# A change to a kernel

A Trainium2 kernel in raw Bass. Each change is traced through the code before it is run; then its result is given, and at the end why.

## The inputs

The reference program's inputs, by name, type and shape:

~~~text
x: float32 [8, 512, 256]
ctx_1024: float32 [8, 64, 256]
condB_tau: float32 [8]
fside_BxS2_0: float32 [8, 64]
condB_pt: float32 [8]
_lenS2: int32 [8]
L0_xcond_Wq: float32 [256, 256]
L0_xcond_bq: float32 [256]
L0_xcond_Wk: float32 [256, 256]
L0_xcond_bk: float32 [256]
L0_xcond_Wv: float32 [256, 256]
L0_xcond_bv: float32 [256]
L0_xcond_Wo: float32 [256, 256]
L0_xcond_bo: float32 [256]
L0_ffn_gate_w: float32 [256, 8]
L0_ffn_w1: float32 [8, 256, 512]
L0_ffn_b1: float32 [8, 512]
L0_ffn_ln1_g: float32 [8, 512]
L0_ffn_ln1_b: float32 [8, 512]
L0_ffn_w2: float32 [8, 512, 256]
L0_ffn_b2: float32 [8, 256]
L0_ffn_ln_g: float32 [256]
L0_ffn_ln_b: float32 [256]
L1_xcond_Wq: float32 [256, 256]
L1_xcond_bq: float32 [256]
L1_xcond_Wk: float32 [256, 256]
L1_xcond_bk: float32 [256]
L1_xcond_Wv: float32 [256, 256]
L1_xcond_bv: float32 [256]
L1_xcond_Wo: float32 [256, 256]
L1_xcond_bo: float32 [256]
L1_ffn_W1: float32 [256, 1024]
L1_ffn_b1: float32 [1024]
L1_ffn_quantum_phases: float32 [1024]
L1_ffn_quantum_weights_real: float32 [1024]
L1_ffn_quantum_weights_imag: float32 [1024]
L1_ffn_W2: float32 [1024, 256]
L1_ffn_b2: float32 [256]
L2_xcond_W_a: float32 [256, 256]
L2_xcond_W_c: float32 [256, 512]
L2_ffn_router_w: float32 [8, 256]
L2_ffn_w1: float32 [8, 1024, 256]
L2_ffn_b1: float32 [8, 1024]
L2_ffn_w2: float32 [8, 256, 1024]
L2_ffn_b2: float32 [8, 256]
L3_xcond_Wq: float32 [256, 256]
L3_xcond_bq: float32 [256]
L3_xcond_Wk: float32 [256, 256]
L3_xcond_bk: float32 [256]
L3_xcond_Wv: float32 [256, 256]
L3_xcond_bv: float32 [256]
L3_xcond_Wo: float32 [256, 256]
L3_xcond_bo: float32 [256]
L3_ffn_w_gate: float32 [1024, 256]
L3_ffn_w_up: float32 [1024, 256]
L3_ffn_w_down: float32 [256, 1024]
~~~

## The kernel

This version passes the check below. Parts that the changes do not touch are left out, as marked.

~~~python
from contextlib import ExitStack
import numpy as np
import concourse.bass as bass
from concourse import mybir
F32 = mybir.dt.float32
BF16 = mybir.dt.bfloat16
I32 = mybir.dt.int32
U32 = mybir.dt.uint32
ALU = mybir.AluOpType
ACT = mybir.ActivationFunctionType
AX = mybir.AxisListType
P = 128
NB, SEQ, D = 8, 512, 256
TPB = SEQ // P
NT = NB * TPB
DC = D // P
S = 64
H, DK = 16, 16
HPC = H // DC
GROUPS, GP = 2, P // 2
HPG = GP // DK
GW = HPG * S
DSPLIT = 3
VW = DK + 1
# ... lines 25 to 33 left out
C_SPLIT = C_HM + HPG
C_L = C_SPLIT + DSPLIT
C_P = C_L + S
# ... lines 37 to 47 left out
def constants():
# ... lines 49 to 53 left out
    c[:, C_HM:C_HM + HPG] = p[:, None] % GP // DK == np.arange(HPG)[None, :]
    c[:, C_SPLIT:C_SPLIT + DSPLIT] = p[:, None] % GP == np.arange(DSPLIT)[None, :]
    c[:, C_L:C_L + S] = np.arange(S)
    c[:, C_P] = p % S
# ... lines 58 to 67 left out
def wait_pos(eng, sem, value):
    if not (isinstance(value, int) and value <= 0):
        eng.wait_ge(sem, value)
# ... lines 71 to 85 left out
class Core:
    def __init__(self, nc, ctx, a):
        self.nc, self.a = nc, a
        self.stale = []
        sem = lambda n: ctx.enter_context(nc.semaphore(n))
# ... lines 91 to 94 left out
        self.psum = ctx.enter_context(nc.psum_tensor("psum", [P, 8 * BANK], F32))
        sb = lambda n, s, d=F32: ctx.enter_context(nc.sbuf_tensor(n, s, d))
# ... lines 97 to 106 left out
        self.delta = sb("delta", [P, NB * S], BF16)
# ... lines 108 to 120 left out
        self.ident = self.cst[:, C_ID:C_ID + P]
    def xt(self, n):
        return self.x[:, bass.ds(n * D, D)]
    def set_route(self, room):
        at = NB * P
        self.lgT = room[:, 0:at].rearrange("p (b q) -> p b q", b=NB)
        both = room[:, at:at + NT * E + E].bitcast(BF16)
        self.earlier = [both[:, i * (NT * E + E):i * (NT * E + E) + NT * E] for i in range(2)]
        self.same = [both[:, i * (NT * E + E) + NT * E:(i + 1) * (NT * E + E)] for i in range(2)]
        at += NT * E + E
        self.gate = room[:, at:at + DC * GQ].rearrange("p (c e) -> p c e", c=DC)
BANK = 512
def scoped(k):
    nc, taken = k.nc, [0]
    ctx = ExitStack()
    sb = lambda n, s, d=F32: ctx.enter_context(nc.sbuf_tensor(n, s, d))
    def ps(name, shape, dtype=F32):
        size = int(np.prod(shape[1:]))
        words = size // (2 if dtype == BF16 else 1)
        at, taken[0] = taken[0], taken[0] + -(-words // BANK)
        assert taken[0] <= 8, name
        ap = k.psum[:, at * BANK:at * BANK + words]
# ... lines 143 to 145 left out
    def sem(name):
        handle = ctx.enter_context(nc.semaphore(name))
        k.stale.append(handle)
        return handle
    return ctx, sb, ps, sem
def clear_stale(k, pool, own):
    numbers = sorted({s.num for s in k.stale} - {s.num for s in own})
    k.stale = list(own)
# ... lines 154 to 163 left out
    ctx, sb, ps, sem = scoped(k)
# ... lines 165 to 187 left out
class Norm:
    def __init__(self, k, sem, name, shift=None):
# ... lines 190 to 193 left out
    def statistics(self, dve, n, at=None):
        at = self.k.xt(n) if at is None else at
        dve.bn_stats(self.k.stats[:, bass.ds(n, 1), :], at).then_inc(self.taken, 1)
# ... lines 197 to 252 left out
class Arrival:
# ... lines 254 to 259 left out
    def rows(self, j, n):
# ... lines 261 to 268 left out
    def add(self, dve, b):
        k = self.k
        for n in range(b * TPB, (b + 1) * TPB):
            self.landed(dve, n)
            for j, added in enumerate((self.part, self.whole)):
                dve.scalar_tensor_tensor(k.xt(n), self.rows(j, n), k.wt[j][:, n:n + 1], k.xt(n),
                                         ALU.mult, ALU.add).then_inc(added, 1)
                dve.wait_ge(added, n + 1)
    def scale_first(self, act, n):
        k, got = self.k, self.rows(0, n)
        self.landed(act, n)
        act.activation(got, got, ACT.Copy, scale=k.wt[0][:, n:n + 1]).then_inc(self.scaled, 1)
    def add_first(self, pool, n):
        k = self.k
        pool.wait_ge(self.scaled, n - 2 * TPB + 1)
        pool.tensor_tensor(k.xt(n), k.xt(n), self.rows(0, n), ALU.add).then_inc(self.part, 1)
    def add_second(self, dve, n):
# ... lines 286 to 288 left out
        dve.scalar_tensor_tensor(k.xt(n), self.rows(1, n), k.wt[1][:, n:n + 1], k.xt(n),
# ... lines 290 to 297 left out
def load_attention(eng, k, L, names="qkvo"):
    for c in names:
        eng.dma_start(k.att_w[c][:, :, :], k.a[f"L{L}_xcond_W{c}"]).then_inc(k.att_in, 16)
# ... lines 301 to 312 stand in the diff
        cx = sb(nm + "cx", [P, NB, DC, S])
        z = sb(nm + "z", [P, TPB, D])
# ... lines 315 to 323 stand in the diff
        mx = sb(nm + "mx", [P, H])
        rec = sb(nm + "rec", [P, DC * 2 * P])
        oT = [sb(f"{nm}oT{s}", [P, DC, 2, P]) for s in range(2)]
        sc_all = ps(nm + "sc", [P, GROUPS * W])
        sc_b = [sc_all[:, g * W:(g + 1) * W] for g in range(GROUPS)]
        tr_b = [ps(f"{nm}tr{c}", [P, SLOTS, P]) for c in range(2)]
        val_b, sum_b = ps(nm + "val", [P, DC * 2 * P]), ps(nm + "sum", [P, DC * 2 * P])
        out_b, pr_b = ps(nm + "out", [P, 512]), ps(nm + "pr", [P, 512])
        last_b = [out_b, sc_b[0], sc_b[1]]
        rows = lambda c: tr_b[c].rearrange("p s q -> p (s q)")
        k.att_loads += ATT_LOADS
        cx_in = [sem(f"{nm}cx_in{b}") for b in range(NB)]
# ... lines 336 to 341 stand in the diff
        y_ps, x_added = sem(nm + "y_ps"), sem(nm + "x_added")
        split, d_in = sem(nm + "split"), sem(nm + "d_in")
        loading, k.loading = k.loading, False
        arrival = Arrival(k, sb, sem, nm + "ar_", shift) if k.arriving == 2 else None
        normed = NormedArrival(k, sb, sem, nm + "ar_", shift) if k.arriving == 0 else None
        k.arriving = None
        coming = arrival or normed
# ... lines 349 to 355 left out
        if ternary:
            ternary.signals(sem, nm + "f3_")
# ... lines 358 to 365 stand in the diff
                for b in range(NB):
                    if loading and b:
                        load_x(sp, k, b)
                    if coming and b < (2 if arrival else 3):
                        coming.fetch(sp, b)
                    sp.dma_start(cx[:, b, :, :], a["ctxT"][b]).then_inc(cx_in[b], 16)
# ... lines 372 to 376 left out
                if coming:
                    for b in range(2 if arrival else 3, NB):
                        coming.fetch(sp, b)
                if router:
                    for r in range(AHEAD):
                        router.store(sp, r)
# ... lines 383 to 392 stand in the diff
                if ternary:
                    ternary.constants(pool)
                if router:
                    router.clear_gate(pool)
                def add_bias(b):
                    pool.wait_ge(z_done, b + 1)
                    xs = k.x[:, b * (TPB * D):(b + 1) * (TPB * D)].rearrange("p (t d) -> p t d", t=TPB)
                    pool.tensor_tensor(xs, xs, bo[:, None, :].to_broadcast([P, TPB, D]), ALU.add).then_inc(xb_done, 1)
# ... lines 401 to 405 left out
                elif in_norm:
# ... lines 407 to 415 left out
                if arrival:
                    for t in range(TPB):
                        arrival.add_first(pool, 2 * TPB + t)
                for b in range(NB):
                    if arrival:
                        if b + 1 < NB:
                            add_bias(b + 1)
                        if b + 3 < NB:
                            for t in range(2):
                                arrival.add_first(pool, (b + 3) * TPB + t)
# ... lines 426 to 442 left out
                    if arrival and b + 3 < NB:
                        for t in range(2, TPB):
                            arrival.add_first(pool, (b + 3) * TPB + t)
# ... lines 446 to 457 left out
            @block.tensor
            def _(pe):
# ... lines 460 to 493 stand in the diff
                    for rows, bank in zip(groups, sc_b):
                        pe.matmul(bank.rearrange("p (r l) -> p r l", r=DC * HPG), k.ones[rows, :],
                                  dl[s][rows, None, :].to_broadcast([GP, DC * HPG, S]),
                                  start=True, stop=False, skip_group_check=True)
# ... lines 498 to 504 stand in the diff
                def values(b, s, u):
                    wait_pos(pe, o_norm, 2 * b + u)
                    if u == 0:
                        pe.wait_ge(v_done, b + 1)
                    for c in range(DC):
                        for bank, own in ((val_b, True), (sum_b, False)):
# ... lines 511 to 517 stand in the diff
                    mm.then_inc(o_ps, 1)
                def project(n, pairs, t, bank=out_b):
                    pe.wait_ge(o_norm, pairs)
                    if bank is out_b:
                        wait_pos(pe, x_added, n)
                    for c in range(DC):
                        mm = pe.matmul(bank[:, 0:D], oT[t // 2][:, c, t % 2, :], w["o"][:, c, :],
                                       start=(c == 0), stop=(c == DC - 1))
                    if router and n >= TPB + 1 and bank is out_b:
                        mm = router.turn(pe, n - TPB - 1, out_b[:, D:2 * D])
                    mm.then_inc(y_ps, 1)
                def step(b, s):
                    for t in range(TPB):
# ... lines 531 to 533 left out
                        elif b + 1 < NB:
                            pe.wait_ge(drained, DRAINS * b + 2 * DRAINS)
                            pe.wait_ge(k_done, b + 2)
                            scores(n + 1, 1 - s, 0)
                        if t == 1 and b + 1 < NB:
# ... lines 539 to 546 stand in the diff
                        pe.wait_ge(s_sub, n + 1)
                        for g in range(GROUPS):
                            wait_pos(pe, t_evac, 2 * n + g - 1)
                            for i in range(SLOTS):
                                at = (g * SLOTS + i) * P
                                mm = pe.transpose(tr_b[g][:, i, :], pr[t % 2][:, at:at + P], k.ident)
                            mm.then_inc(t_ps, 1)
                        if ternary and n == TPB * 4:
                            wait_pos(pe, x_added, n - 3)
                            ternary.totals(pe, out_b)
                        if t == 3:
                            project(n - 3, 2 * b + 1, 0)
                        elif b > 0:
# ... lines 560 to 565 left out
                            pe.wait_ge(t_evac, 2 * n + 2)
                            values(b, s, t // 2)
                pe.wait_ge(k.att_in, 16 * k.att_loads)
# ... lines 569 to 583 stand in the diff
                    project(NT - TPB + t, 2 * NB if t > 1 else 2 * NB - 1, t, last_b[t - 1])
                    if router and t == 1:
                        router.logits(pe, NB - 3, pr_b[:, D:LG])
                if router:
                    first = (AHEAD - 1) * TPB
                    router.turn(pe, first + 1, rows(0)[:, 0:D])
                    router.turn(pe, first + 2, rows(0)[:, D:2 * D]).then_inc(late_ps, 1)
                    router.turn(pe, first + 3, rows(1)[:, 0:D]).then_inc(late_ps, 1)
                    pe.wait_ge(late_copied, 2)
                    router.logits(pe, AHEAD - 1, pr_b[:, D:LG], first + 1)
            @block.scalar
            def _(act):
                def normalise(b):
                    act.wait_ge(centred, b + 1)
                    wait_pos(act, filled, FILLS * (b - 1) + ZT + 1)
                    for t in range(TPB):
                        n = b * TPB + t
                        o = act.activation(z[:, t, :], k.xt(n), ACT.Identity, bias=shift[:, n:n + 1],
                                           scale=k.rstd[:, n:n + 1])
# ... lines 603 to 614 stand in the diff
                    act.activation(rec[:, :], sum_b[:, :], ACT.Ln).then_inc(o_ln, 1)
                    act.wait_ge(o_ln, pair + 1)
                    act.activation(rec[:, :], rec[:, :], ACT.Exp, scale=-1.0).then_inc(o_rec, 1)
                def step(b, s):
                    more = b + 1 < NB
                    for t in range(TPB):
                        n = b * TPB + t
                        if t == 1 and more:
                            drain_turn(b + 1, 1)
                        if t == 2:
                            reciprocals(2 * b)
                            if more:
                                delta_rows(b + 1, 1 - s)
                                drain_queries(b + 1, 1 - s, 1)
                        for g in range(GROUPS):
                            act.wait_ge(t_ps, 2 * n + g + 1)
                            act.activation(pT[t // 2][:, g * SLOTS:(g + 1) * SLOTS, t % 2, :], tr_b[g][:, :, :],
                                           ACT.Exp).then_inc(t_evac, 1)
                        if t == 0:
                            if b > 0:
                                reciprocals(2 * b - 1)
                            if more:
                                drain_turn(b + 1, 0)
                        if t == 1 and more:
                            drain_queries(b + 1, 1 - s, 0)
                        if arrival and b + 3 < NB and t in (1, 2):
                            for i in range(2):
                                arrival.scale_first(act, (b + 3) * TPB + 2 * t - 2 + i)
# ... lines 643 to 649 left out
                        if t == 3 and b + 2 < NB:
                            normalise(b + 2)
                        if normed and t == 3 and b + 5 < NB:
                            normed.scale(act, 0, b + 5)
                        if router and n >= 2 * TPB - 1:
                            router.normalise(act, n - 2 * TPB + 1, out_norm.centred)
# ... lines 656 to 663 left out
                normalise(0)
                for c in range(DC):
# ... lines 666 to 672 stand in the diff
                    act.wait_ge(split, 7 + DSPLIT - 1)
                delta_rows(0, 0)
                for c in range(DC):
                    drain_queries(0, 0, c)
                if normed:
                    normed.normalise_sum(act, 2)
                    for j in range(TOPK):
# ... lines 680 to 685 stand in the diff
                    step(b, b % 2)
                reciprocals(2 * NB - 1)
                if ternary:
                    ternary.round_rows(act)
                if router:
                    first = (AHEAD - 1) * TPB
                    for m in range(first + 1, first + TPB):
                        router.normalise(act, m, out_norm.centred)
                    act.wait_ge(late_ps, 1)
                    act.activation(router.zT[(AHEAD - 1) % 2][:, :, P:3 * P].rearrange("p c (t q) -> p t c q", t=2),
                                   rows(0).rearrange("p (t c q) -> p t c q", t=2, c=DC), ACT.Copy).then_inc(late_copied, 1)
                    act.wait_ge(late_ps, 2)
                    act.activation(router.zT[(AHEAD - 1) % 2][:, :, 3 * P:4 * P],
                                   rows(1)[:, 0:D].rearrange("p (c q) -> p c q", c=DC), ACT.Copy).then_inc(late_copied, 1)
            @block.vector
            def _(dve):
# ... lines 702 to 704 left out
                def statistics(b):
                    dve.wait_ge(k.x_in[b], 16)
# ... lines 707 to 728 stand in the diff
                    heads = lambda t: t[:, :].rearrange("p (h l) -> p h l", h=H)
                    dve.wait_ge(s_ps, GROUPS * (n + 1))
                    dve.tensor_reduce(mx[:, :], heads(sc_all), AX.X, ALU.max).then_inc(s_max, 1)
                    dve.wait_ge(s_max, n + 1)
                    dve.tensor_tensor(heads(pr[t % 2]), heads(sc_all), mx[:, :, None].to_broadcast([P, H, S]),
                                      ALU.subtract).then_inc(s_sub, 1)
                def scale(pair, u):
                    dve.wait_ge(o_rec, pair + 1)
                    dve.tensor_tensor(oT[u][:, :, :, :].rearrange("p c t q -> p (c t q)"), val_b[:, :], rec[:, :],
                                      ALU.mult).then_inc(o_norm, 1)
                def take_rows(m):
                    dve.tensor_copy(router.zT[m // TPB % 2][:, :, m % TPB * P:(m % TPB + 1) * P],
                                    out_b[:, D:2 * D].rearrange("p (c q) -> p c q", c=DC)).then_inc(router.copied, 1)
                def take_logits(r):
                    dve.wait_ge(router.lg_ps, r + 1)
                    dve.tensor_copy(router.taken(r), pr_b[:, D:LG]).then_inc(router.lg_read, 1)
                def residual(n, bank=out_b):
                    dve.wait_ge(y_ps, n + 1)
                    if ternary and n == TPB * 4 - 3:
                        ternary.means(dve, out_b)
                    if router and n >= TPB + 1 and bank is out_b:
                        take_rows(n - TPB - 1)
                    dve.tensor_tensor(k.xt(n), bank[:, 0:D], k.xt(n), ALU.add).then_inc(x_added, 1)
# ... lines 752 to 754 left out
                def split_delta():
# ... lines 756 to 759 left out
                    then(1, dve.tensor_scalar(rest[:, :], rest[:, :], DK ** -0.5, None, ALU.mult))
# ... lines 761 to 770 left out
                def step(b, s):
                    more = b + 1 < NB
                    for t in range(TPB):
# ... lines 774 to 789 stand in the diff
                            residual(n - 3)
                        if arrival and b + 2 < NB and t == 0:
                            for i in range(TPB):
                                arrival.add_second(dve, (b + 2) * TPB + i)
                        if arrival and b + 2 < NB and t == 2:
                            arrival.statistics(dve, b + 2)
# ... lines 796 to 812 left out
                        if ternary and n == NT - TPB - 1:
                            ternary.normalise(dve, out_norm.done)
                        if ternary and n == NT - 1:
                            ternary.scales(dve)
                if loading:
                    statistics(0)
                    dve.wait_ge(k.small_in, 32)
                    dve.tensor_scalar(k.tau[:, :], k.tau[:, :], DK ** -0.5, None, ALU.mult).then_inc(bq_done, 1)
                    dve.wait_ge(bq_done, 1)
                dve.wait_ge(k.att_in, 16 * k.att_loads)
# ... lines 823 to 829 stand in the diff
                if normed:
                    normed.sum_alone(dve, 0)
# ... lines 832 to 834 left out
                if normed:
                    normed.sum_alone(dve, 1)
                    normed.gain(dve, 0)
# ... lines 838 to 845 stand in the diff
                    normed.gain(dve, 1)
                    normed.add_sum(dve, 1)
                    normed.statistics(dve, 1)
                if loading:
                    statistics(1)
                    split_delta()
# ... lines 852 to 859 stand in the diff
                    take_logits(NB - 4)
                else:
# ... lines 862 to 870 left out
def dispatch(nc, k, L):
    ctx, sb, ps, sem = scoped(k)
    nm = f"r{L}_"
    NJ = TOPK * NT // CHUNKS
    EARLY = AHEAD * TPB
    with ctx:
        work = sb(nm + "work", [P, 4 * DC * SEQ])
        taken = [0]
        def late(width, dtype=F32):
            words = -(-width // (2 if dtype == BF16 else 1))
            at, taken[0] = taken[0], taken[0] + words
            assert taken[0] <= 3 * DC * SEQ
            part = work[:, at:at + words]
            return part.bitcast(BF16) if dtype == BF16 else part
        z = work[:, 3 * DC * SEQ:4 * DC * SEQ]
        zT = work[:, 0:DC * SEQ].rearrange("p (c q) -> p c q", c=DC)
# ... lines 887 to 904 left out
        bank, lg = [ps(f"{nm}bank{t}", [P, 512]) for t in range(TPB)], ps(nm + "lg", [P, 512])
# ... lines 906 to 914 left out
        with nc.Block() as block:
# ... lines 916 to 927 left out
            def _(pe):
                flat = lambda t: t.rearrange("p t e -> p (t e)")
                for b in range(AHEAD):
                    mm = pe.transpose(early[:, b * P:(b + 1) * P], k.lgT[:, b, :], k.ident)
                mm.then_inc(early_ps, 1)
                for t in range(TPB):
                    pe.wait_ge(z_done, t + 1)
                    for c in range(DC):
                        mm = pe.transpose(bank[t][:, c * P:(c + 1) * P], z[:, t * D + c * P:t * D + (c + 1) * P], k.ident)
                    mm.then_inc(zT_ps, 1)
                pe.wait_ge(zT_copied, TPB)
                gate_products(pe, k, zT, lg[:, 0:P]).then_inc(lgT_ps, 1)
                pe.wait_ge(lgT_copied, 1)
                pe.transpose(lg[:, P:2 * P], k.lgT[:, AHEAD, :], k.ident).then_inc(lg_ps, 1)
# ... lines 942 to 967 left out
            def _(act):
                def copy(t):
                    act.wait_ge(zT_ps, t + 1)
                    act.activation(zT[:, :, t * P:(t + 1) * P], bank[t][:, 0:D].rearrange("p (c q) -> p c q", c=DC),
                                   ACT.Copy).then_inc(zT_copied, 1)
                for t in range(TPB):
                    n = EARLY + t
                    act.activation(z[:, t * D:(t + 1) * D], k.xt(n), ACT.Identity, bias=k.shift[:, n:n + 1],
# ... lines 976 to 980 left out
                act.activation(k.lgT[:, AHEAD, :], lg[:, 0:P], ACT.Copy).then_inc(lgT_copied, 1)
                act.wait_ge(count_ps, 1)
                act.activation(counts[:, :, :], told[:, 0:2, None].to_broadcast([P, 2, P]),
                               ACT.Copy).then_inc(count_copied, 1)
                act.wait_ge(gap_done, 1)
                act.activation(k.wt[1][:, :], gap[:, :], ACT.Exp).then_inc(gap_exp, 1)
                for c in range(CHUNKS):
                    s = c % 2
                    act.wait_ge(hot_done, c + 1)
                    for i in range(HI_ACT):
                        act.activation(names[s][:, i, 0, :], at_tile[s][:, i, :], ACT.Copy, scale=1.0 + c * NJ + i)
                    act.activation(names[s][:, :, 1, :], at_tile[s][:, :, :], ACT.Copy,
                                   scale=k.cst[:, C_PART:C_PART + 1]).then_inc(lo_done, 1)
            @block.gpsimd
            def _(pool):
                for c in range(CHUNKS):
                    s = c % 2
                    pool.wait_ge(hot_done, c + 1)
                    hi = k.cst[:, C_HI + c * NJ + HI_ACT:C_HI + (c + 1) * NJ, None].to_broadcast([P, NJ - HI_ACT, NTILES])
# ... lines 1000 to 1002 left out
            def _(dve):
# ... lines 1004 to 1008 left out
                def select(tiles, src):
                    bc = lambda t: t.to_broadcast([P, tiles.stop - tiles.start, E])
# ... lines 1011 to 1039 left out
                then(dve.tensor_tensor(both(prod), both(hot), pp[:, None, 0:NT * E].to_broadcast([P, TOPK, NT * E]), ALU.mult))
# ... lines 1041 to 1056 left out
                then(dve.tensor_tensor(each(prod), each(hot), start[:, None, :].to_broadcast([P, TOPK * NT, E]), ALU.mult))
                then(dve.tensor_reduce(tile_of[:, :], each(prod), AX.X, ALU.add))
                then(dve.tensor_tensor(tile16[:, :], tile_of[:, :], turn_of[:, :], ALU.add))
                for c in range(CHUNKS):
                    s, own = c % 2, slice(c * NJ, (c + 1) * NJ)
                    wait_pos(dve, ids_ps, c - 1)
                    dve.tensor_tensor(at_tile[s][:, :, :], tiles16[:, None, :].to_broadcast([P, NJ, NTILES]),
                                      tile16[:, own, None].to_broadcast([P, NJ, NTILES]), ALU.is_equal).then_inc(hot_done, 1)
                    dve.tensor_tensor(at_slot[s][:, :, :], slots16[:, None, :].to_broadcast([P, NJ, P]),
                                      slot16[:, own, None].to_broadcast([P, NJ, P]), ALU.is_equal).then_inc(slot_done, 1)
                then(dve.tensor_scalar(past[:, :], end[:, :], k.cst[:, C_PART:C_PART + 1], None, ALU.is_le))
                then(dve.tensor_reduce(whose[:, :], past[:, :], AX.X, ALU.add))
                then(dve.tensor_scalar(mine[:, :], k.ident[:, 0:NTILES], whose[:, :], None, ALU.mult))
# ... lines 1070 to 1098 left out
def experts(nc, k, L):
    ctx, sb, ps, sem = scoped(k)
    a = k.a
    nm = f"e{L}_"
    F = F0 if L == 0 else F2
    FC = F // P
    norm = L == 0
    A = 2 if norm else 1
    with ctx:
# ... lines 1108 to 1124 left out
        y_b = ps(nm + "py", [P, 512])
# ... lines 1126 to 1133 left out
        with nc.Block() as block:
# ... lines 1135 to 1139 left out
            def _(pe):
                def turn(j, s):
                    pe.wait_ge(x_in[s], j * 8 + (past[s] + (8 if s else 16)))
                    wait_pos(pe, xT_copied, j)
                    for c in range(DC):
                        mm = pe.transpose(xT_b[:, c * P:(c + 1) * P], xin[s][:, c * P:(c + 1) * P], k.ident)
                    mm.then_inc(xT_ps, 1)
                def layer1(j, s):
# ... lines 1148 to 1150 left out
                    for c in range(F // 512):
                        for kk in range(DC):
                            mm = pe.matmul(h_b[s][:, c * 512:(c + 1) * 512], xT[s][:, kk, :],
                                           w1[:, bass.ds(e * (DC * F) + (kk * F + c * 512), 512)],
                                           start=(kk == 0), stop=(kk == DC - 1))
# ... lines 1156 to 1180 left out
            def _(act):
                def copy(j, s):
                    act.wait_ge(xT_ps, j + 1)
                    act.activation(xT[s][:, :, :], xT_b[:, 0:D].rearrange("p (c q) -> p c q", c=DC),
                                   ACT.Copy).then_inc(xT_copied, 1)
# ... lines 1186 to 1268 left out
def experts_gelu(nc, k):
    ctx, sb, ps, sem = scoped(k)
    a = k.a
    nm = "e2_"
    F, FC = F2, F2 // P
    N1 = DC * F
    with ctx:
# ... lines 1276 to 1289 left out
        with nc.Block() as block:
# ... lines 1291 to 1331 left out
            def _(act):
                def copy(j, s):
                    act.wait_ge(xT_ps, j + 1)
                    act.activation(xT[s][:, :, :], xT_b[:, 0:D].rearrange("p (c q) -> p c q", c=DC),
                                   ACT.Copy).then_inc(xT_copied, 1)
                def gelu(j, s):
                    e = owner(act, j)
                    act.wait_ge(h_ps, j + 1)
                    for f in range(FC):
                        g = act.activation(hT[s][:, f, :], h_b[s][:, f, :], ACT.Gelu,
                                           bias=bt[:, bass.ds(e * FC + f, 1)])
# ... lines 1343 to 1389 left out
class RouterFront:
    def __init__(self, k, sb, sem, nm, L, buffers):
        self.k, self.L = k, L
        self.z = [sb(f"{nm}z{s}", [P, TPB, D]) for s in range(2)]
        self.zT = [sb(f"{nm}zT{s}", [P, DC, SEQ]) for s in range(buffers)]
# ... lines 1395 to 1424 left out
    def normalise(self, act, m, centred):
        k, r, t = self.k, m // TPB, m % TPB
        if t == 0:
            act.wait_ge(centred, r + 1)
            if r > 1:
                act.wait_ge(self.copied, TPB * (r - 1))
                act.wait_ge(self.stored[r % 2], 16 * (r // 2))
        act.activation(self.z[r % 2][:, t, :], k.xt(m), ACT.Identity, bias=k.shift[:, m:m + 1],
                       scale=k.rstd[:, m:m + 1]).then_inc(self.z_done, 1)
# ... lines 1434 to 1438 left out
    def logits(self, pe, r, dst, copied=None):
# ... lines 1440 to 1442 left out
        zT = self.zT[r % len(self.zT)]
        gate_products(pe, self.k, zT, dst).then_inc(self.lg_ps, 1)
# ... lines 1445 to 1453 left out
R = 3
class NormedArrival:
# ... lines 1456 to 1470 left out
    def fetch(self, sp, b):
        wait_pos(sp, self.x_done, b - R + 1)
        at = P + b * SEQ
# ... lines 1474 to 1481 left out
    def sum_alone(self, dve, b):
        self.landed(dve, b)
        for j in range(TOPK):
            for t in range(TPB):
                n, at = b * TPB + t, self.u[b % R][:, t, :]
# ... lines 1487 to 1491 left out
    def scale(self, act, j, b):
        self.landed(act, b)
        for t in range(TPB):
            n, at = b * TPB + t, self.y[j][b % R][:, t, :]
# ... lines 1496 to 1509 left out
    def normalise_sum(self, act, b):
        act.wait_ge(self.u_norm.centred, b + 1)
        for t in range(TPB):
            n, at = b * TPB + t, self.u[b % R][:, t, :]
            o = act.activation(at, at, ACT.Identity, bias=self.u_shift[:, n:n + 1], scale=self.k.rstd[:, n:n + 1])
        o.then_inc(self.u_done, 1)
    def gain(self, eng, b):
# ... lines 1517 to 1519 left out
        eng.tensor_tensor(u, u, self.g[:, None, :].to_broadcast([P, TPB, D]), ALU.mult).then_inc(self.u_scaled, 1)
    def add_post(self, pool):
        xs = self.k.x[:, AHEAD * (TPB * D):NB * (TPB * D)].rearrange("p (t d) -> p t d", t=TPB)
        pool.wait_ge(self.post_in, 16)
        pool.tensor_tensor(xs, xs, self.post_b[:, None, :].to_broadcast([P, TPB, D]), ALU.add).then_inc(self.post_done, 1)
# ... lines 1525 to 1535 left out
def expert_rows(k, j, b):
    at = P + (j * NT + b * TPB) * P
# ... lines 1538 to 1544 left out
def mixture(nc, k, L):
    ctx, sb, ps, sem = scoped(k)
    with ctx:
        F = F0 if L == 0 else F2
        FC = F // P
# ... lines 1550 to 1572 left out
def quantum_ffn(nc, k):
    ctx, sb, ps, sem = scoped(k)
    nm = "f1_"
    a = k.a
    HS = 4
    FC = F1 // P
    with ctx:
# ... lines 1580 to 1582 left out
        zT = [sb(f"{nm}zT{s}", [P, DC, SEQ]) for s in range(2)]
# ... lines 1584 to 1586 left out
        bank = ps(nm + "bank", [P, DC, SEQ])
# ... lines 1588 to 1594 left out
        with nc.Block() as block:
# ... lines 1596 to 1599 left out
            def _(pool):
                late.last_root(pool)
                pool.wait_ge(w_in, 64)
                def bias(b):
                    pool.wait_ge(z_done, b + 1)
                    xs = k.x[:, bass.ds(b * (TPB * D), TPB * D)].rearrange("p (t d) -> p t d", t=TPB)
                    pool.tensor_tensor(xs, xs, b2[:, None, :].to_broadcast([P, TPB, D]), ALU.add).then_inc(b_done, 1)
# ... lines 1607 to 1611 left out
            def _(dve):
                def normalise(b, s, t):
                    m = b * TPB + t
                    if t == 0:
                        wait_pos(dve, zT_ps, b - 1)
                    o = dve.tensor_scalar(z[s][:, t, :], k.xt(m), k.mean[:, bass.ds(m, 1)],
                                          k.rstd[:, bass.ds(m, 1)], ALU.subtract, ALU.mult)
                    if t == TPB - 1:
                        o.then_inc(z_done, 1)
# ... lines 1621 to 1710 left out
            def _(act):
# ... lines 1712 to 1714 left out
                def copy(b, s):
                    act.wait_ge(zT_ps, b + 1)
                    act.activation(zT[s][:, :, :], bank[:, :, :], ACT.Copy).then_inc(zT_copied, 1)
# ... lines 1718 to 1788 left out
def window_attention(nc, k):
    ctx, sb, ps, sem = scoped(k)
    nm = "a2_"
    a = k.a
    with ctx:
# ... lines 1794 to 1797 left out
        cx = [sb(f"{nm}cx{s}", [P, DC, 2, S]) for s in range(2)]
        z = [sb(f"{nm}z{s}", [P, TPB, D]) for s in range(2)]
        zT = [sb(f"{nm}zT{s}", [P, DC, SEQ]) for s in range(2)]
# ... lines 1801 to 1806 left out
        bank = ps(nm + "bank", [P, DC, SEQ])
# ... lines 1808 to 1819 left out
        with nc.Block() as block:
# ... lines 1821 to 1837 left out
            def _(dve):
# ... lines 1839 to 1843 left out
                def normalise(b, s):
                    wait_pos(dve, zT_ps, b - 1)
                    for t in range(TPB):
                        m = b * TPB + t
                        o = dve.tensor_scalar(z[s][:, t, :], k.xt(m), k.mean[:, bass.ds(m, 1)],
                                              k.rstd[:, bass.ds(m, 1)], ALU.subtract, ALU.mult)
                    o.then_inc(z_done, 1)
# ... lines 1851 to 1869 left out
                def softmax(b, s, between):
                    p = pr[s][:, :, :]
                    at = lambda t: t[:, bass.ds(b, 1), :].to_broadcast([P, TPB, S])
# ... lines 1873 to 1877 left out
                    dve.tensor_tensor(p, p, at(neg), ALU.add).then_inc(s_masked, 1)
# ... lines 1879 to 1923 left out
            def _(act):
                act.wait_ge(v, 2)
                act.activation(gauss[:, :], dist[:, :], ACT.Exp, scale=-1.0 / DEV_POW).then_inc(ga, 1)
                def copy(b, s):
                    act.wait_ge(zT_ps, b + 1)
                    wait_pos(act, y_ps, (b - 1) * TPB)
                    act.activation(zT[s][:, :, :], bank[:, :, :], ACT.Copy).then_inc(zT_copied, 1)
                def take_rows(r, half, rb=rb):
                    act.wait_ge(r_ps, 2 * r + half + 1)
                    to = router.zT[0][:, :, half * 2 * P:(half + 1) * 2 * P].rearrange("p c (t q) -> p t c q", t=2)
                    act.activation(to, rb[:, :].rearrange("p (t c q) -> p t c q", t=2, c=DC),
                                   ACT.Copy).then_inc(router.copied, 2)
                def take_logits(r):
                    act.wait_ge(router.lg_ps, r + 1)
                    act.activation(router.taken(r), tb[:, D:LG], ACT.Copy).then_inc(router.lg_read, 1)
                def step(b, s, after):
# ... lines 1940 to 1946 left out
                    act.activation(pT[:, :], tb[:, 0:TPB // 2 * P], ACT.Copy).then_inc(t_copied, 1)
# ... lines 1948 to 2043 left out
class TernaryHead:
# ... lines 2045 to 2083 left out
    def round_weights(self, act, i):
# ... lines 2085 to 2087 left out
        act.activation(self.wq["gud"[j]][:, part], self.k.f3_raw[j][:, part], ACT.Identity,
                       bias=self.down[:, :]).then_inc(self.rounded, 1)
    def normalise(self, dve, normed):
        k = self.k
        dve.wait_ge(normed, 1)
        for t in range(TPB):
            dve.tensor_scalar(self.z[:, t, :], k.xt(t), k.mean[:, t:t + 1], k.rstd[:, t:t + 1],
                              ALU.subtract, ALU.mult).then_inc(self.z_done, 1)
# ... lines 2096 to 2109 left out
def ternary_ffn(nc, k, out):
    ctx, sb, ps, sem = scoped(k)
    nm = "f3_"
    a = k.a
    FC = F3 // P
    with ctx:
# ... lines 2116 to 2141 left out
        with nc.Block() as block:
# ... lines 2143 to 2146 left out
            def _(dve):
                def normalise(b, s, tiles):
                    wait_pos(dve, x_ps, DC * b - DC)
                    for t in tiles:
                        m = b * TPB + t
                        dve.tensor_scalar(z[s][:, t, :], k.xt(m), k.mean[:, bass.ds(m, 1)], k.rstd[:, bass.ds(m, 1)],
                                          ALU.subtract, ALU.mult).then_inc(z_done, 1)
# ... lines 2154 to 2211 left out
            def _(act):
# ... lines 2213 to 2217 left out
                def copy(b, s, c):
                    act.wait_ge(x_ps, DC * b + c + 1)
                    act.activation(xT[s][:, c, :], xb[:, :], ACT.Identity, bias=down[:, :]).then_inc(x_copied, 1)
# ... lines 2221 to 2227 left out
                def copy_h(m, t):
                    act.wait_ge(h_tp, m + 1)
                    act.activation(hT[t % 2][:, :, :], hb[:, :, :], ACT.Identity, bias=down[:, :]).then_inc(h_copied, 1)
# ... lines 2231 to 2257 left out
            def _(pe):
# ... lines 2259 to 2288 left out
                def step(b, s, after):
                    for t in range(TPB):
                        m = b * TPB + t
                        ahead = (m + 2, t + 2, s) if t < TPB - 2 else (m + 2, t + 2 - TPB, 1 - s)
                        more = t < TPB - 2 or after(1)
# ... lines 2294 to 2327 left out
    ctx, sb, ps, sem = scoped(k)
# ... lines 2329 to 2339 left out
    nothing = lambda sp: None
# ... lines 2341 to 2430 left out
    for L in (0, 1, 3):
# ... lines 2432 to 2438 left out
    for L, w1, w2 in ((0, i["L0_ffn_w1"], i["L0_ffn_w2"]),
                      (2, i["L2_ffn_w1"].transpose(0, 2, 1), i["L2_ffn_w2"].transpose(0, 2, 1))):
# ... lines 2441 to 2469 left out
~~~

## The check

Each version is built for the chip and then run in the instruction-level simulator with its race detector on. The run must end, and the outputs must be finite and agree with the reference within bounds. A version can fail by a data race, a semaphore race, a deadlock, NaN or inf, wrong values, a read of memory that it has not written, or a refusal by the build. The simulator fills memory that was never written with NaN and refuses most reads of bytes that still belong to an earlier tile.

## Change 1, to the kernel above

~~~diff
--- before.py
+++ after.py
@@ -301,12 +301,14 @@
     for c in names:
         t, src = k.att_b["qkvo".index(c)], k.a[f"L{L}_xcond_b{c}"]
         eng.dma_start(t[:, :], src if c in "qk" else src.partition_broadcast(P)).then_inc(k.att_in, 16)
+HELD = {0: 2, 1: 2, 3: 8}
 def attention(nc, k, L):
     ctx, sb, ps, sem = scoped(k)
     a = k.a
     nm = f"a{L}_"
     W = DC * GW
     SLOTS = HPC // 2
+    held = HELD[L]
     with ctx:
         w, (bq, bk, bv, bo) = k.att_w, k.att_b
         bqt = sb(nm + "bqt", [P, DC, NB])
@@ -315,9 +317,9 @@
         shift = sb(nm + "shift", [P, NT])
         zT = sb(nm + "zT", [P, DC, SEQ])
         qT = [sb(f"{nm}qT{s}", [P, DC, SEQ]) for s in range(2)]
-        kb = [sb(f"{nm}kb{s}", [P, DC * GW]) for s in range(2)]
+        kb = [sb(f"{nm}kb{s}", [P, DC * GW]) for s in range(held)]
         dl = [sb(f"{nm}dl{s}", [P, S], BF16) for s in range(2)]
-        va = [sb(f"{nm}va{s}", [P, H // 2, 2, DK]) for s in range(2)]
+        va = [sb(f"{nm}va{s}", [P, H // 2, 2, DK]) for s in range(held)]
         of = sb(nm + "of", [P, 2, DK])
         pr = [sb(f"{nm}pr{s}", [P, H * S]) for s in range(2)]
         pT = [sb(f"{nm}pT{s}", [P, H // 2, 2, P]) for s in range(2)]
@@ -336,6 +338,7 @@
         va_zero, va_init, bq_done = sem(nm + "va_zero"), sem(nm + "va_init"), sem(nm + "bq_done")
         z_done, xb_done = sem(nm + "z_done"), sem(nm + "xb_done")
         filled, drained, k_done, v_done = (sem(nm + c) for c in ("filled", "drained", "k_done", "v_done"))
+        kv_ps = sem(nm + "kv_ps")
         s_ps, s_max, s_sub = (sem(nm + c) for c in ("s_ps", "s_max", "s_sub"))
         t_ps, t_evac, o_ps, o_ln, o_rec, o_norm = (
             sem(nm + c) for c in ("t_ps", "t_evac", "o_ps", "o_ln", "o_rec", "o_norm"))
@@ -358,8 +361,15 @@
         if loading:
             rest = sb(nm + "rest", [P, NB * S])
             part = [sb(f"{nm}part{j}", [P, NB * S], BF16) for j in range(DSPLIT)]
-        FILLS, KV, ZT, Q = 5, 1, 2, 4
+        FILLS, ZT, Q = 4, 1, 3
         DRAINS = 4
+        kv_banks = [val_b, sum_b, out_b, pr_b]
+        def kv_at(b):
+            if held > 2 and b < held:
+                return kv_banks[b // 2], b % 2 * D
+            return pr_b, 0
+        def front(b, c):
+            return sc_b[1] if b == 0 and c == 1 else pr_b
         with nc.Block() as block:
             @block.sync
             def _(sp):
@@ -383,10 +393,10 @@
                     router.all_stored(sp)
             @block.gpsimd
             def _(pool):
-                for s in range(2):
+                for s in range(held):
                     pool.memset(va[s][:, :, :, :], 0.0).then_inc(va_zero, 1)
                 pool.memset(of[:, :, :], 0.0).then_inc(va_zero, 1)
-                pool.wait_ge(va_zero, 3)
+                pool.wait_ge(va_zero, held + 1)
                 for j in range(2):
                     pool.memset(of[j * S:(j + 1) * S, j, :], 1.0).then_inc(va_init, 1)
                 pool.wait_ge(va_init, 2)
@@ -460,34 +470,36 @@
                 def turn(b, c):
                     if c == 0:
                         pe.wait_ge(z_done, b + 1)
-                        pe.wait_ge(k_done, b + 1)
-                        pe.wait_ge(v_done, b + 1)
-                    else:
+                        if b or held == 2:
+                            pe.wait_ge(k_done, min(NB, b - 1 + held))
+                            pe.wait_ge(v_done, min(NB, b - 1 + held))
+                    elif b:
                         pe.wait_ge(drained, DRAINS * b + 1)
                     for i in range(TPB):
-                        mm = pe.transpose(pr_b[:, i * P:(i + 1) * P], z[:, i, c * P:(c + 1) * P], k.ident)
+                        mm = pe.transpose(front(b, c)[:, i * P:(i + 1) * P], z[:, i, c * P:(c + 1) * P], k.ident)
                     mm.then_inc(filled, 1)
                 def queries(b, c):
-                    pe.wait_ge(drained, DRAINS * b + 2 + c)
+                    pe.wait_ge(drained, DRAINS * b + 2 + (c if b else 0))
                     for kk in range(DC):
-                        mm = pe.matmul(pr_b[:, :], w["q"][:, kk, c * P:(c + 1) * P], zT[:, kk, :],
+                        mm = pe.matmul(front(b, c), w["q"][:, kk, c * P:(c + 1) * P], zT[:, kk, :],
                                        start=(kk == 0), stop=(kk == DC - 1))
                     mm.then_inc(filled, 1)
                 def keys_values(b):
+                    bank, at = kv_at(b)
                     pe.wait_ge(cx_in[b], 16)
-                    wait_pos(pe, drained, DRAINS * b)
+                    wait_pos(pe, drained, DRAINS * (b - held + 2))
                     if router and b > 4:
                         router.logits(pe, b - 5, pr_b[:, D:LG])
                     for c in range(DC):
                         for kk in range(DC):
-                            pe.matmul(pr_b[:, c * S:(c + 1) * S], w["k"][:, kk, c * P:(c + 1) * P],
+                            pe.matmul(bank[:, at + c * S:at + (c + 1) * S], w["k"][:, kk, c * P:(c + 1) * P],
                                       cx[:, b, kk, :], start=(kk == 0), stop=(kk == DC - 1))
                     for kk in range(DC):
                         for j in range(2):
-                            mm = pe.matmul(pr_b[j * S:(j + 1) * S, P:2 * P], cx[:, b, kk, :],
+                            mm = pe.matmul(bank[j * S:(j + 1) * S, at + P:at + 2 * P], cx[:, b, kk, :],
                                            w["v"][:, kk, :].rearrange("p (c j e) -> p c j e", c=H // 2, j=2)[:, :, j, :],
                                            start=(kk == 0), stop=(kk == DC - 1))
-                    mm.then_inc(filled, 1)
+                    mm.then_inc(kv_ps, 1)
                 def scores(n, s, t):
                     wait_pos(pe, s_sub, n)
                     groups = [slice(g * GP, (g + 1) * GP) for g in range(GROUPS)]
@@ -498,7 +510,7 @@
                     for c in range(DC):
                         for rows, bank in zip(groups, sc_b):
                             mm = pe.matmul(bank[:, c * GW:(c + 1) * GW], qT[s][rows, c, t * P:(t + 1) * P],
-                                           kb[s][rows, c * GW:(c + 1) * GW], start=False, stop=True,
+                                           kb[n // TPB % held][rows, c * GW:(c + 1) * GW], start=False, stop=True,
                                            skip_group_check=True)
                             if c == DC - 1:
                                 mm.then_inc(s_ps, 1)
@@ -511,7 +523,7 @@
                             for i in range(SLOTS):
                                 slot = i // 2 * SLOTS + c * 2 + i % 2
                                 mm = pe.matmul(bank[i * 2 * DK:(i + 1) * 2 * DK, c * 2 * P:(c + 1) * 2 * P],
-                                               (va[s][:, c * SLOTS + i, :, :] if own else of[:, :, :]
+                                               (va[b % held][:, c * SLOTS + i, :, :] if own else of[:, :, :]
                                                 ).rearrange("p j e -> p (j e)"),
                                                pT[u][:, slot, :, :].rearrange("p t q -> p (t q)"),
                                                start=True, stop=True)
@@ -539,8 +551,8 @@
                             turn(b + 1, 1)
                         if t == 2 and b + 1 < NB:
                             queries(b + 1, 1)
-                        if t == 3 and b + 2 < NB:
-                            keys_values(b + 2)
+                        if t == 3 and b + held < NB:
+                            keys_values(b + held)
                         elif t == 3 and router:
                             pe.wait_ge(drained, DRAINS * NB)
                             router.logits(pe, b - 3, pr_b[:, D:LG])
@@ -569,15 +581,22 @@
                 pe.wait_ge(va_init, 2)
                 if loading:
                     pe.wait_ge(k.small_in, 32)
-                keys_values(0)
+                for b in range(held // 2):
+                    keys_values(b)
                 for c in range(DC):
                     turn(0, c)
+                for b in range(held // 2, held // 2 + held // 8):
+                    keys_values(b)
                 for c in range(DC):
                     queries(0, c)
+                for b in range(held // 2 + held // 8, held // 2 + held // 4):
+                    if held > 2:
+                        keys_values(b)
                 pe.wait_ge(drained, DRAINS)
                 pe.wait_ge(k_done, 1)
                 scores(0, 0, 0)
-                keys_values(1)
+                for b in range(max(1, held - 2), held):
+                    keys_values(b)
                 for b in range(NB):
                     step(b, b % 2)
                 for t in range(1, TPB):
@@ -603,12 +622,12 @@
                     o.then_inc(z_done, 1)
                 def drain_turn(b, c):
                     act.wait_ge(filled, FILLS * b + ZT + c)
-                    act.activation(zT[:, c, :], pr_b[:, :], ACT.Copy).then_inc(drained, 1)
+                    act.activation(zT[:, c, :], front(b, c), ACT.Copy).then_inc(drained, 1)
                 def delta_rows(b, s):
                     act.activation(dl[s][:, :], k.delta[:, b * S:(b + 1) * S], ACT.Copy)
                 def drain_queries(b, s, c):
                     act.wait_ge(filled, FILLS * b + Q + c)
-                    act.activation(qT[s][:, c, :], pr_b[:, :], ACT.Identity, bias=bqt[:, c, b:b + 1],
+                    act.activation(qT[s][:, c, :], front(b, c), ACT.Identity, bias=bqt[:, c, b:b + 1],
                                    scale=k.tau[:, b:b + 1]).then_inc(drained, 1)
                 def reciprocals(pair):
                     act.wait_ge(o_ps, pair + 1)
@@ -666,7 +685,7 @@
                     drain_turn(0, c)
                 if normed:
                     normed.normalise_sum(act, 1)
-                else:
+                elif not arrival:
                     normalise(1)
                 act.wait_ge(bq_done, 2 if loading else 1)
                 if loading:
@@ -680,6 +699,7 @@
                         normed.scale(act, j, 3)
                     normalise(1)
                 if arrival:
+                    normalise(1)
                     for t in range(TPB):
                         arrival.scale_first(act, 2 * TPB + t)
                 for b in range(NB):
@@ -707,22 +727,24 @@
                     for t in range(TPB):
                         in_norm.statistics(dve, b * TPB + t)
                     in_norm.moments(dve, b)
-                def drain_keys(b, s):
-                    dve.wait_ge(filled, FILLS * b + KV)
+                def drain_keys(b):
+                    bank, at = kv_at(b)
+                    dve.wait_ge(kv_ps, b + 1)
                     for c in range(DC):
                         v = dve.scalar_tensor_tensor(
-                            kb[s][:, c * GW:(c + 1) * GW].rearrange("p (h l) -> p h l", h=HPG),
-                            pr_b[:, None, c * S:(c + 1) * S].to_broadcast([P, HPG, S]), bk[:, c:c + 1],
+                            kb[b % held][:, c * GW:(c + 1) * GW].rearrange("p (h l) -> p h l", h=HPG),
+                            bank[:, None, at + c * S:at + (c + 1) * S].to_broadcast([P, HPG, S]), bk[:, c:c + 1],
                             k.cst[:, C_HM:C_HM + HPG, None].to_broadcast([P, HPG, S]), ALU.add, ALU.mult)
                     v.then_inc(k_done, 1)
-                def drain_values(b, s):
-                    dve.wait_ge(filled, FILLS * b + KV)
-                    wait_pos(dve, o_ps, 2 * (b - 1))
+                def drain_values(b):
+                    bank, at = kv_at(b)
+                    dve.wait_ge(kv_ps, b + 1)
+                    wait_pos(dve, o_ps, 2 * (b - held + 1))
                     for j in range(2):
                         h = slice(j * S, (j + 1) * S)
                         v = dve.tensor_tensor(
-                            va[s][h, :, j, :],
-                            pr_b[h, P:2 * P].rearrange("p (c e) -> p c e", c=H // 2),
+                            va[b % held][h, :, j, :],
+                            bank[h, at + P:at + 2 * P].rearrange("p (c e) -> p c e", c=H // 2),
                             bv[h, :].rearrange("p (c j e) -> p c j e", c=H // 2, j=2)[:, :, j, :], ALU.add)
                     v.then_inc(v_done, 1)
                 def softmax(n, t):
@@ -774,16 +796,16 @@
                         n = b * TPB + t
                         if router and t == 0 and b > 3:
                             take_logits(b - 4)
-                        if t == 0 and more:
-                            drain_values(b + 1, 1 - s)
+                        if t == 0 and b + held - 1 < NB:
+                            drain_values(b + held - 1)
                         if t < TPB - 1 or more:
                             softmax(n + 1, t + 1)
                         if t == 0 and b > 0:
                             scale(2 * b - 1, 1)
                         if t == 2:
                             scale(2 * b, 0)
-                        if t == 3 and b + 2 < NB:
-                            drain_keys(b + 2, s)
+                        if t == 3 and b + held < NB:
+                            drain_keys(b + held)
                         if t == 3:
                             dve.wait_ge(xb_done, b + 1)
                         if t == 3 or b > 0:
@@ -823,7 +845,7 @@
                 for c in range(DC):
                     v = dve.tensor_scalar(bqt[:, c, :], k.tau[:, :], bq[:, c:c + 1], None, ALU.mult)
                 v.then_inc(bq_done, 1)
-                dve.wait_ge(va_zero, 2)
+                dve.wait_ge(va_zero, held)
                 if arrival:
                     arrival.add(dve, 0)
                     arrival.statistics(dve, 0)
@@ -838,8 +860,9 @@
                     normed.add_sum(dve, 0)
                     normed.statistics(dve, 0)
                     normed.sum_statistics(dve, 1)
-                drain_keys(0, 0)
-                drain_values(0, 0)
+                for b in range((held + 1) // 3):
+                    drain_keys(b)
+                    drain_values(b)
                 if normed:
                     normed.sum_alone(dve, 2)
                     normed.sum_statistics(dve, 2)
@@ -852,8 +875,14 @@
                 if arrival:
                     arrival.add(dve, 1)
                     arrival.statistics(dve, 1)
+                for b in range((held + 1) // 3, held - 2):
+                    drain_keys(b)
+                    drain_values(b)
                 softmax(0, 0)
-                drain_keys(1, 1)
+                for b in range(max(1, held - 2), held):
+                    drain_keys(b)
+                    if b < held - 1:
+                        drain_values(b)
                 for b in range(NB):
                     step(b, b % 2)
                 if router:
~~~

### Trace

1. Hunks in order.
 - `HELD`, `held`: 2 for L=0 and 1, 8 for L=3.
 - `kb`, `va`: `held` buffers each.
 - `kv_ps`: new semaphore.
 - `FILLS, ZT, Q = 4, 1, 3`; `kv_at` places keys and values in val, sum, out and pr; `front` gives the first batch's second chunk `sc_b[1]`.
 - Pool: memset count and `va_zero` wait.
 - PE: `turn`, `queries`, `keys_values`, `scores`, `values`, step and prologue.
 - ACT: drains through `front`; `normalise(1)` moves later under `arrival`.
 - DVE: `drain_keys` and `drain_values` use `kv_ps` and `b % held`; the prologue and step indices change.

2. Counts on `filled`. Per batch it now gets turn, turn, query, query: values 4b+1 to 4b+4. `drain_turn` waits for 4b+1+c and `drain_queries` for 4b+3+c. `normalise(b)` waits for 4(b-1)+2, both turns of batch b-1, before overwriting the single `z`. Trip b=0 gives 1, 2, 3, 4; b=3 gives 13 to 16; b=7 gives 29 to 32. All match.

3. held=2, prologue on PE: kv(0) into pr, turn(0,0), turn(0,1), queries(0,0), queries(0,1), scores(0), kv(1). `range(1, 1)` is empty twice. turn(0,0) waits `k_done`, `v_done` >= 1, so pr is drained. turn(0,1) goes to `sc_b[1]` with no wait, and nothing in this block has used that bank yet. queries(0,c) waits `drained` >= 2 for both c: both halves of `zT` are written and both banks are free. scores(0) waits `drained` >= 4, so ACT has finished with `sc_b[1]`. This closes.

4. held=2, steady state. keys_values(b+2) waits 4(b+2), the value before the change. turn(b) waits min(8, b+1), also the former value. DVE drains keys 0, values 0, softmax(0,0), keys 1; then step(0) drains values 1. `b < held - 1` is 1 < 1, so values 1 is not drained twice. In step b, values b+1 and keys b+2 follow. `o_ps` is waited to 2(b-1). The order is unchanged.

5. held=8, placement. kv 0 and 1 take val at columns 0 and 256; 2 and 3 sum; 4 and 5 out; 6 and 7 pr. Each uses 256 fp32 columns, ending at 512 at most. The PE order is kv 0-3, turn(0,0), turn(0,1), kv 4, queries(0,0), queries(0,1), kv 5, scores(0), kv 6, kv 7: `range(4,5)`, `range(5,6)` and `range(6,8)`. Each batch appears once, so `kv_ps` reaches 8 in order.

6. Can kv(6), whose wait is 4*0 and is skipped, overwrite queries(0) in pr? `pe.wait_ge(drained, DRAINS)` stands before scores(0) and so before kv(6). Can turn(1,0) overwrite undrained kv 6 or 7? It waits for `k_done` and `v_done` >= min(8, 8). This closes.

7. Can values(0) overwrite kv 1-3 in val and sum, since it asks only `v_done` >= 1? The transposes before it wait `s_sub` >= 1. On DVE softmax(0,0) comes after drains 0-2 and 3-5, and its subtraction waits on `s_max`. The Trainium skill gives VectorE a strict FIFO queue, and a next operation normally starts when the pipe is empty. PE must also meet turn(1,1) at t=1, whose wait on `drained` >= 5 follows turn(1,0) and hence `v_done` >= 8. project(0) into `out_b` comes at t=3, later still. The bytes are ordered.

8. DVE drains for held=8: `(8+1)//3` is 3, so 0-2; then `range(3,6)`; softmax; keys 6, values 6, keys 7; step(0) at t=0 drains values 7 because 0+7 < 8. Later steps drain nothing: b+7 and b+8 are too large. `o_ps` waits are all <= 0, which is right because no `va` buffer is reused. scores indexes `kb[n // 4 % 8]`: n=0 gives 0, n=31 gives 7. values uses `va[b % 8]`.

9. Deadlock? DVE drain 5 needs kv 5, which follows queries(0), which needs ACT's two turn drains, which need z_done 1. normalise(0) needs the statistics DVE issues before drains 0-2. Drains 0-2 need kv 0-2, which need only `cx_in`, weights and Pool's `va_init`. ACT's moved normalise(1) waits `centred` >= 2, from DVE's second statistics, after drains 0-2 and before 3-5. It stands after drain_queries(0), so ACT cannot withhold scores(0). turn(1,0) waits v_done 8, which DVE supplies before its step(0) softmax. No cycle on printed lines.

10. With `arrival`, normalise(1) is issued once; in the `normed` branch the later printed call remains; in the `else` case `elif not arrival` issues it. scale_first still follows it, so the order of Pool's `part` increments after DVE's add(1) still holds through `centred` 2.

11. Pool: `va_zero` gets 8+1, waited 9 on Pool and 8 on DVE. The first eight increments are the `va` memsets in queue order, so 8 covers the zeros that drain_values partly overwrites; 2 of 3 becomes 8 of 9.

12. Do paired batches share a bank unsafely? kv(1) writes val columns 256-511, and drain_keys(0) reads columns 0-127 after `kv_ps` >= 1. No printed wait orders these two. The bytes are disjoint, and kv(1)'s start flag clears bits, not data, so values hold. The Trainium skill's PSUM page does name simultaneous access to one bank and quadrant by two engines a collision, disjoint columns included. The same shape occurs for 2/3, 4/5 and 6/7.

13. How near in time? drain 0 stands behind eight `scalar_tensor_tensor` operations, each waited for, and statistics; kv(1) needs only `cx_in[1]`. drain 4 stands behind arrival.add(1) as well. drain 6 stands behind softmax(0,0), a reduction and a subtraction over 1024 columns, while kv 6 and 7 are eight small matmuls each right after scores(0). PE is usually ahead, but no line guarantees it. This stays open as a B risk, not a byte race.

14. Legality: each DVE operation keeps one PSUM input; `sc_b[1]` is exactly one bank of 512. Eight banks remain taken. SBUF grows by 6*(2048+1024) = 18 KiB per partition for L=3; the total cannot be formed from the printed lines.

15. Weighing. Every byte-level hazard closes, counts agree for both `held` values, and no cycle appears. The riskiest new access is values(0) over val and sum, closed by `pe.wait_ge(s_sub, n + 1)`. What could still fail is the unordered sharing of banks in step 12, then the SBUF total. A pass is the more likely outcome, with a bank conflict next.

Verdict before the run: it passes the check (chance of passing: 60 in 100).

### Result

The version failed with a data race.

~~~text
PsumBankConflict: PSUM bank conflict (core 0): DVE READ(psum) and the earlier PE WRITE(psum) both use PSUM bank 4, partitions 0-31, and nothing orders them: the earlier instruction is PE instruction #5718 and engine DVE is only synchronized with PE instructions through #5714.
Prior Instruction I-13466 :  PE Matmult out=[dt.float32@psum_set+2368:[[4096, 128], [1, 64]]] in=[dt.float32@a3_cx_set+192:[[1024, 128], [1, 64]], dt.float32@att_wk_set+384:[[512, 128], [1, 128]]] start_tensor_calc=False stop_tensor_calc=True tile_size=(128, 128) tile_position=(0, 0) 
Current Instruction I-15106 : DVE TensorScalarPtr wait:S[a3_kv_ps]>=1 out=[dt.float32@a3_kb0_set:[[512, 128], [1, 256]]] in=[dt.float32@psum_set+2048:[[4096, 128], [0, 4], [1, 64]], dt.float32@att_bk_set:[[2, 128], [1, 1]], dt.float32@cst_set+384:[[802, 128], [1, 4], [0, 64]]] op0=AluOpType.add reverse0=False op1=AluOpType.mult reverse1=False apply_transpose=False is_tensor_scalar_addr=False is_scalar_tensor_tensor=True is_tensor_tensor_scan=False negate_second_output=False 
~~~

## Trying a fix

Step 12 found it: offset 2368 is 2048 + 256 + 64, the second key chunk of `keys_values(1)`; the read at 2048 is `drain_keys(0)` after only `a3_kv_ps` >= 1. The repair must count both batches of each shared bank, for keys and values.

~~~diff
--- before.py
+++ after.py
@@ -730,5 +730,5 @@
                 def drain_keys(b):
                     bank, at = kv_at(b)
-                    dve.wait_ge(kv_ps, b + 1)
+                    dve.wait_ge(kv_ps, (b | 1) + 1 if held > 2 else b + 1)
                     for c in range(DC):
                         v = dve.scalar_tensor_tensor(
@@ -739,5 +739,5 @@
                 def drain_values(b):
                     bank, at = kv_at(b)
-                    dve.wait_ge(kv_ps, b + 1)
+                    dve.wait_ge(kv_ps, (b | 1) + 1 if held > 2 else b + 1)
                     wait_pos(dve, o_ps, 2 * (b - held + 1))
                     for j in range(2):
~~~

With `held` 8 the waits become 2, 2, 4, 4, 6, 6, 8, 8, so no drain reads a bank PE still fills. The new risk is a cycle. Batch 3 precedes `turn(0, 0)`, batch 5 needs only ACT's turn drains, and batch 7 follows `scores(0, 0, 0)` without a further wait, so none closes. With `held` 2 the counts stay unchanged. A later fault in left-out lines is the remaining risk. Chance of passing: 87 in 100.

The patched version passed the check.

The run confirms that the waits for both batches of each bank cure the conflict and close no cycle; the patched version was not run on a chip. The wait in `drain_values` adds no order, since `drain_keys(b)` precedes it. Given up is a drain of one batch beside its partner's matmuls. The forecast's "only" and "without a further wait" are false: batches 5 and 7 also meet `pe.wait_ge(cx_in[b], 16)`, and batch 7 a wait for `drained` >= 4 that is already met. Its "must" is too strict as well: PE could instead wait for the first batch's drains before it writes the second batch.

## Why change 1 failed

The rule, on the Trainium skill's PSUM page, is that two engines must be ordered per bank and quadrant, not per address. Before the change each batch's keys and values went into `pr_b` with no other batch's, and `turn` waited for `k_done` and `v_done` before PE wrote that bank again.

The result on a chip could be wrong: that page reports an error status and wrong read data when the accesses overlap. Whether they would overlap here is not run.

The trace in hindsight. Step 12 found the exact pair and the rule, "No printed wait orders these two". Step 13 then set the rule aside by timing: "PE is usually ahead, but no line guarantees it", and "a B risk, not a byte race". A probable lead does not satisfy the checker, and disjoint bytes do not soften the case. The result counts this unordered bank conflict as a data race, so the missing order was already the failure.

Step 15 ranked this second to a pass, although it also says every byte-level hazard closes; a bank hazard needs its own line. Its "riskiest new access", values(0) over val and sum, was the wrong choice: the drain of the first batch in each shared bank was riskier, because no wait orders it against the second batch's matmuls. The other pairs of step 12 (2/3, 4/5, 6/7) have the same unordered form and were not run separately; the patched version orders them too. The counts in steps 2, 5 and 8 recount correctly.

To carry over. When a change packs the results of two batches of matmuls into one PSUM bank and quadrant, check that the consumer of the first half on another engine waits for the second half's last matmul, or that the second half's first matmul waits for that consumer. Treat a missing order as the failure itself, however far apart the engines seem in time.
